# A change to a kernel

A Trainium2 kernel in raw Bass. Each change is traced through the code before it is run; then its result is given, and at the end why.

## The inputs

From the reference program:

~~~python
kernel_name = 'mk_conv_preact_d4_conv_nchw64_r2_d1e8b8'
~~~

The reference program's inputs, by name, type and shape:

~~~text
x: float32 [32, 32, 32, 32]
L0_conv_Wg: float32 [32, 8]
L0_conv_bg: float32 [8]
L0_conv_Wexp: float32 [8, 32, 32, 3, 3]
L0_conv_bexp: float32 [8, 32]
L1_conv_w_route: float32 [4, 32]
L1_conv_b_route: float32 [4]
L1_conv_w_experts: float32 [4, 32, 32, 3, 3]
L2_conv_codebook: float32 [512, 32]
L3_conv_w_grid: float32 [18, 32]
L3_conv_b_grid: float32 [18]
L3_conv_w_conv: float32 [32, 32, 3, 3]
~~~

## The kernel

This version passes the check below. Parts that the changes do not touch are left out, as marked.

~~~python
from contextlib import ExitStack
import numpy as np
import concourse.bass as bass
from concourse import mybir
ALU = mybir.AluOpType
ACT = mybir.ActivationFunctionType
AX = mybir.AxisListType
F32 = mybir.dt.float32
U32 = mybir.dt.uint32
BF16 = mybir.dt.bfloat16
F16 = mybir.dt.float16
B, C, H, W = 32, 32, 32, 32
PIX = H * W
IMG = 4
GROUPS = B // IMG
P = IMG * C
PS = 8
NV = H // PS + 1
PATCHES = NV * NV
WIN = PS + 2
G0 = NV * PS + 2
WROW = WIN * WIN
CUT = PS * WIN
E0 = 8
ROWN = NV * PS * PS
E1 = 4
G1 = W + 2
TAPS = 9
BLK = 4
# ... lines 30 to 32 left out
XW = BLK + 1
SET = IMG
HALVES = 2
HELD = 4
TURNED = 3
DENSE = 3
STRUNG = HALVES * DENSE
# ... lines 40 to 47 left out
TY = H + 1
FLATS = 4
EIGHTH = W // 4
CODES = 512
CCH = CODES // 128
TILES = PIX // 128
CHUNKS = TILES
TC = TAPS * C
PARTK = TC // 3
# ... lines 57 to 59 left out
ITEMS = PATCHES * IMG
# ... lines 61 to 66 left out
SCORE_HALVES = 20
WHOLE = float(3 << 22)
FAR = 35.0
MIDDLE = FAR * (NBLK - 1) / 2 + (H + 1) / 2
PARTS = 3
INPUTS = ["x", "Wg", "bg", "Wexp", "bexp", "w_route", "b_route", "w_mix", "codebook", "codebook_t",
          "w_grid", "b_grid", "w_conv", "ident", "gate_of", "ones",
          "code_at", "first_rank", "grid", "row_at", "column_at"]
def build(nc, A):
    ctx = ExitStack()
    with ctx:
# ... lines 78 to 81 left out
        def sem(name):
            return ctx.enter_context(nc.semaphore(name))
        ident = sb("ident_sb", [128, 128])
        spread = sb("spread", [2 * E0, 2, C])
        ones = sb("ones_sb", [128, 128])
        code_at = sb("code_at_sb", [128, CCH])
# ... lines 88 to 91 left out
        wmix = sb("wmix", [3 * C, E1, 3 * C])
        wroute = sb("wroute", [128, IMG, E1])
        broute = sb("broute", [128, E1])
        cb2 = sb("cb2", [128, CODES])
        negone = sb("negone", [C, 1])
        codes_b = sb("codes_b", [128, PARTS, CCH * C], BF16)
        wgrid = sb("wgrid", [128, IMG * 2 * TAPS])
        bgrid = sb("bgrid", [128, 2 * TAPS])
        wc = sb("wc", [PARTK, 3, C])
        row_at = sb("row_at_sb", [128, KC])
        column_at = sb("column_at_sb", [128, XW])
# ... lines 103 to 109 left out
        arena = sb("arena", [128, 2 * SLICE + IMG * KC * XW * 2 * C])
# ... lines 111 to 114 left out
        win = arena[:, 0:PATCHES * WROW].rearrange("p (n s) -> p n s", s=WROW)
# ... lines 116 to 118 left out
        wsum = sb("wsum", [128, PATCHES])
# ... lines 120 to 125 left out
        rt_t = sb("rt_t", [2 * E0, PATCHES, IMG])
        gb = sb("gb", [128, 2, PATCHES])
# ... lines 128 to 130 left out
        xp1 = sb("xp1", [128, G1 * G1])
        sm1 = sb("sm1", [128, 4, IMG, E1])
        mix = sb("mix", [3 * C, IMG, 3 * C])
        xn2_sb = sb("xn2", [128, PIX + W])
        xn2 = xn2_sb[:, 0:PIX]
        xs2 = sb("xs2", [128, 2, 128])
        onehot = sb("onehot", [128, CCH, CODES], BF16)
        diag = sb("diag", [128, IMG, 128], F16)
        spelt = sb("spelt", [128, IMG * 128], F16)
# ... lines 140 to 146 left out
        near = sb("near", [128, 2, IMG, TILES, STRUNG, XW])
# ... lines 148 to 151 left out
        lent = sb("lent", [128, SPREADS * STRUNG * 128 + 2 * IMG * KC * XW * C])
# ... lines 153 to 160 left out
        weighted = sb("weighted", [128, TURNED, CORNERS, FETCHED, C])
        codes = zs[:, 0, 0:CCH * C]
        tent = sb("tent", [128, TENTS, KC, STRUNG, 128])
        xs1 = arena[0:3 * C, 2560:2560 + IMG * H * G1].rearrange("p (i n) -> p i n", i=IMG)
# ... lines 165 to 168 left out
        strip = sb("strip", [128, HELD, DENSE * C, XW])
        samp = sb("samp", [128, TURNED, HALVES * PARTK])
        samp_t = sb("samp_t", [PARTK, SET, 3, 128])
        fin = sb("fin", [128, PIX])
        cbsq = fin[0:C, 0:CODES]
        codes_rest = fin[:, CODES:CODES + CCH * C]
        P0, P1, P2, P3, P4, P5, P6, PT = [bank(f"bank{n}") for n in range(8)]
        PO = PT[:, 384:512]
# ... lines 177 to 181 left out
        win_dram = nc.dram_tensor("windows", [IMG, C * PATCHES, WROW], F32).ap()
        sum_dram = nc.dram_tensor("window_means", [IMG, C * PATCHES], F32).ap()
        y_dram = nc.dram_tensor("y_patches", [IMG, C * PATCHES, PS * PS], F32).ap()
# ... lines 185 to 208 left out
        logit_ready = sem("logit_ready")
        diff_ready = sem("diff_ready")
        exp_ready = sem("exp_ready")
        route_ready = sem("route_ready")
        route_t = sem("route_t")
        route_t_sb = sem("route_t_sb")
        gate_done = sem("gate_done")
        gate_ready = sem("gate_ready")
        conv0_done = sem("conv0_done")
        conv0_read = sem("conv0_read")
        yc_done = sem("yc_done")
        y_out = [sem(f"y_out{i}") for i in range(IMG)]
# ... lines 221 to 227 stand in the diff
        bd_ready = sem("bd_ready")
        conv1_done = sem("conv1_done")
        x2_ready = sem("x2_ready")
        xn2_ready = sem("xn2_ready")
        staged2 = sem("staged2")
        score_done = sem("score_done")
        score_read = sem("score_read")
        code_ready = sem("code_ready")
        diag_ready = sem("diag_ready")
# ... lines 237 to 242 stand in the diff
        off_done = sem("off_done")
        cells_t = sem("cells_t")
        cells_sb = sem("cells_sb")
        rows_ready = sem("rows_ready")
        columns_ready = sem("columns_ready")
        away_ready = sem("away_ready")
        near_ready = sem("near_ready")
        xn0_ready = sem("xn0_ready")
# ... lines 251 to 255 left out
        strip_read = sem("strip_read")
# ... lines 257 to 268 left out
        samp_turned = sem("samp_turned")
# ... lines 270 to 277 left out
        for name, many in (("row0", 5), ("row1", 5), ("row2", 5), ("row3", 5), ("y", 5), ("features", 1), ("pool", 4),
                           ("mix", 2), ("conv1", 1), ("norm2", 2), ("scores", SCORE_HALVES), ("spell", 1), ("pick", 1),
                           ("norm3", 2), ("rows", 2), ("near", 3)):
            PLACE[name] = (reached, reached + many)
            reached += many
        def halves_at(g, name, first=0, end=None):
            lo, hi = PLACE[name]
            base = HALVES * GROUP_TILES * (g - 1) + lo
            return range(max(base + first, 0), max(base + (hi - lo if end is None else end), 0))
# ... lines 287 to 307 stand in the diff
        MOST = (NV - 1) * NV
        def root_at(g, n):
            if n == 0:
                return max(4 * g - 3, 0)
            return 4 * g + n + (1 if g < GROUPS - 1 else 0)
        @engines.sync
        def _(sp):
            for dst, src in (
                (ident[:], A["ident"]), (spread[:, 0, :], A["gate_of"]), (code_at[:], A["code_at"]),
# ... lines 317 to 330 left out
            def spread_rows(N):
                if N >= ALL:
# ... lines 333 to 339 left out
                sp.dma_start(zs[:, N % SPREADS, :],
                             bass.AP(src.tensor, src.offset + STRUNG * 128 * n, [[0, 128], [1, STRUNG * 128]])
                             ).then_inc(spread_in[N % SPREADS], 16)
            def load_picture(b):
# ... lines 344 to 349 left out
                for q in range(XB):
                    for k in range(KC):
                        x = BLK * (XB * k + q) + 1
                        sp.dma_start(raw[H * q:H * (q + 1), k],
                                     bass.AP(src.tensor, src.offset + 2 * C * (IMG * TX + x),
                                             [[IMG * TX * 2 * C, H], [TX * 2 * C, IMG], [1, XW * 2 * C]])
                                     ).then_inc(picture_loaded[q], 16)
            def pair_top(b):
                dst = pairs_dram[b % 2]
                for i in range(IMG):
                    sp.dma_start(bass.AP(dst.tensor, dst.offset + 2 * C * (TX * i + 1) + C,
                                         [[EIGHTH * 2 * C, 4], [2 * C, EIGHTH], [1, C]]),
                                 pairs[0:4, i, :, 0]).then_inc(top_out[b % 2], 16)
            def half(J):
                N, d = divmod(J, HALVES)
# ... lines 365 to 382 left out
                    sp.wait_ge(sliced[1], SLICED * 2 * k)
                    sp.wait_ge(sliced[2], SLICED * k)
                for i in range(IMG):
                    sp.dma_start(win_dram[i].rearrange("(c n) s -> c (n s)", c=C),
                                 win[C * i:C * (i + 1)].rearrange("p n s -> p (n s)")).then_inc(win_out[i], 16)
            def store_weights(k, h):
                sp.wait_ge(w_picked[h], 16 * k)
                sp.dma_start(w_dram[:, h, :], picked).then_inc(w_out, 16)
# ... lines 391 to 399 stand in the diff
                elif v == 0:
                    for i in range(IMG):
                        sp.wait_ge(win_out[i], 16 * (k + 1))
                    if k > 0:
                        sp.wait_ge(w_out, 16 * 2 * k)
                        sp.wait_ge(conv0_done, NV * k - 1)
                elif v == 2 and k > 0:
                    sp.wait_ge(rows_out, 16 * k)
                s = v % SLICES
                for i in range(IMG):
                    a = win_dram[i].rearrange("(p c) s -> c p s", c=C)[:, NV * v:NV * (v + 1)]
                    for dy in range(3):
                        sp.dma_start(xs0[s][C * dy:C * (dy + 1), i], a[:, :, dy * WIN:dy * WIN + CUT]
# ... lines 413 to 417 left out
            def front(g):
                k = g + 1 if g + 1 < GROUPS else None
                def at(name, first=0, end=None):
                    for J in halves_at(g, name, first, end):
                        half(J)
                full = MOST * C // PATCHES
                def y_out_rows(part, rows, n0, n1):
                    sp.wait_ge(yc_done, NV * g + rows)
                    if part == 0 and g > 0:
                        sp.wait_ge(y_in, 16 * 2 * IMG * g)
                    for i in range(IMG):
                        sp.dma_start(y_dram[i].rearrange("(p c) s -> c p s", c=C)[:, n0:n1],
                                     yc[C * i:C * (i + 1), PS * PS * n0:PS * PS * n1].rearrange(
                                         "c (p s) -> c p s", s=PS * PS)).then_inc(y_out[i], 16)
                def y_in_rows(part, c0, c1):
                    for i in range(IMG):
                        sp.wait_ge(y_out[i], 16 * (2 * g + part + 1))
                        sp.dma_start(yb[C * i + c0:C * i + c1, :],
                                     y_dram[i].rearrange("(c n) s -> c (n s)", c=C)[c0:c1]).then_inc(y_in, 16)
                at("row0", 0, 3)
                if g > 0:
                    load_slice(g, 2)
                at("row0", 3)
                load_slice(g, SLICES)
                for v in range(1, NV - 1):
                    at(f"row{v}")
                    if v + SLICES < NV:
                        load_slice(g, v + SLICES)
                    if v == 2 and k:
                        features_out(k)
# ... lines 448 to 455 stand in the diff
                if k:
                    windows(k)
                at("features")
                stack_rows(g)
                at("pool")
                at("mix")
                at("conv1")
                at("norm2")
                for t in range(TILES):
                    at("scores", beside_score(t, 0)[0], beside_score(t, IMG - 1)[1])
# ... lines 466 to 469 left out
                at("spell")
                at("pick")
                if k:
                    load_slice(k, 0)
                at("norm3")
                if k:
                    load_slice(k, 1)
                at("rows")
                at("near", 0, 1)
                load_picture(g)
                pair_top(g)
                at("near", 1)
# ... lines 482 to 491 left out
            for J in range(LEFT, HALVES * ALL):
# ... lines 493 to 497 left out
        def _(pool):
# ... lines 499 to 502 left out
            pool.dma_start(wmix[:], A["w_mix"]).then_inc(loaded_later, 16)
# ... lines 504 to 508 left out
            for r in range(3):
                pool.dma_start(wc[:, r, :], A["w_conv"][PARTK * r:PARTK * (r + 1), :]).then_inc(loaded_later, 16)
            def pick_weights(k, h):
                pool.wait_ge(expert_ready, k + 1)
                if h > 0:
                    pool.wait_ge(w_out, 16 * (2 * k - 1))
                if h == 0:
                    pool.wait_ge(conv1_done, 2 * k)
                    for i in range(IMG):
                        pool.wait_ge(win_out[i], 16 * (k + 1))
                    pool.wait_ge(sliced[0], SLICED * 2 * k)
                    pool.wait_ge(sliced[1], SLICED * 2 * k)
                    pool.wait_ge(sliced[2], SLICED * k)
                pool.indirect_dma_start(picked, None, A["Wexp"],
                                        bass.IndirectOffsetOnAxis(ap=expert[:, h:h + 1], axis=0)).then_inc(w_picked[h], 16)
            def pick_first(v):
# ... lines 525 to 529 left out
                for h in range(2):
                    at = expert[0:IMG * NV, h:h + 1] if v == 0 else first_expert[:, v, h:h + 1]
                    pool.indirect_dma_start(first_picked[h][n], None, A["Wexp"],
                                            bass.IndirectOffsetOnAxis(ap=at, axis=0)).then_inc(first_in[v], 16)
            grid0 = xp0[:].rearrange("p (h w) -> p h w", w=G0)
            def clear_edges(h):
                dst = pairs_dram[h]
                for x in (0, TX - 1):
                    pool.dma_start(bass.AP(dst.tensor, dst.offset + 2 * C * x,
# ... lines 539 to 541 left out
                for y, a in ((0, 0), (TY - 1, 1)):
                    pool.dma_start(bass.AP(dst.tensor, dst.offset + 2 * C * (IMG * TX * y + 1) + C * a,
# ... lines 544 to 546 left out
            def fetch(N, k):
                if N >= ALL:
# ... lines 549 to 561 left out
                pool.indirect_dma_start(fetched[:, N % FETCHES, k].rearrange("p q c -> p (q c)"), None,
                                        pairs_dram[b % 2],
                                        bass.IndirectOffsetOnAxis(ap=corner[:, b % 2, at:at + 1], axis=0)
                                        ).then_inc(fetched_in[N % FETCHES], 16)
            def windows(k):
# ... lines 567 to 572 left out
                for v in range(NV):
                    a = grid0[:, PS * v:PS * v + WIN, :]
                    m = pool.tensor_copy(win[:, NV * v:NV * (v + 1), :].rearrange("p n (r q) -> p n r q", q=WIN),
                                         bass.AP(a.tensor, a.offset, [a.ap[0], [PS, NV], [G0, WIN], [1, WIN]]))
                m.then_inc(win_ready, 1)
            def subtract(g):
                pool.wait_ge(columns_ready, g + 1)
                if g > 1:
                    pool.wait_ge(strip_read, HALVES * GROUP_TILES * (g - 1))
                shape = [128, IMG * TILES, STRUNG, XW]
                e = near[:, g % 2].rearrange("p i t d x -> p (i t) d x")
# ... lines 584 to 587 left out
            def add_columns(J):
                N, d = divmod(J, HALVES)
                y = strip[:, J % HELD]
                pool.wait_ge(strip_read, J + 1)
# ... lines 592 to 594 left out
                if N >= TURNED:
                    pool.wait_ge(samp_turned, N - TURNED + 1)
                pool.wait_ge(summing, 2 * by_pool(J))
                pool.tensor_tensor(samp[:, N % TURNED, PARTK * d:PARTK * (d + 1)], y[:, :, 0], y[:, :, 1], ALU.add
                                   ).then_inc(summed, 1)
            def half(J):
                N, d = divmod(J, HALVES)
                if d == 1:
                    fetch(N + FETCHES, 0)
                if J > 0 and added_by_pool(J - 1):
# ... lines 605 to 613 left out
            for g in range(GROUPS):
                k = g + 1 if g + 1 < GROUPS else None
                def at(name, first=0, end=None):
                    for J in halves_at(g, name, first, end):
                        half(J)
                for v in range(NV - 1):
                    at(f"row{v}")
                at("y", 0, 2)
                if k:
                    windows(k)
# ... lines 624 to 636 stand in the diff
                if g == 0:
                    for N in range(FETCHES):
                        for n in range(FETCHED):
                            fetch(N, n)
            for J in range(LEFT, HALVES * ALL):
                half(J)
        @engines.scalar
        def _(act):
            def load_x(k):
# ... lines 646 to 657 left out
            def copy_samples(N):
                act.wait_ge(samp_turned, N + 1)
                act.copy(samp_t[:, N % SET], PT[0:PARTK, 0:384].rearrange("p (r n) -> p r n", r=3)).then_inc(samp_sb, 1)
            def make_tent(N, piece):
                if N >= ALL:
                    return
                if piece == 0:
                    act.wait_ge(spread_in[N % SPREADS], 16 * (N // SPREADS + 1))
                    if N >= TENTS:
                        act.wait_ge(strip_done, HALVES * (N - TENTS + 1))
# ... lines 668 to 674 left out
            def order_picture(b, i):
# ... lines 676 to 680 left out
                if b > 1:
                    act.wait_ge(strip_done, HALVES * (GROUP_TILES * (b - 1) - IMG + i + 1))
                act.copy(picture[:, b % 2, i].rearrange("p k (c x) -> p k c x", c=C),
                         raw[:, :, i].rearrange("p k (x y c) -> p k y c x", x=XW, y=2)[:, :, 0]).then_inc(picture_ready, 1)
            def half(J):
                N, d = divmod(J, HALVES)
# ... lines 687 to 716 left out
            def front(g):
                k = g + 1 if g + 1 < GROUPS else None
                def at(name, first=0, end=None):
                    for J in halves_at(g, name, first, end):
                        half(J)
                if k and k >= KEPT:
                    load_x(k)
                at("row0", 0, 3)
                if k:
                    root(k, 0)
                at("row0", 3)
                for v in range(1, NV - 1):
# ... lines 729 to 743 stand in the diff
                    n = IMG * (TILES * g + t) + i
                    if n >= IMG:
                        act.wait_ge(score_done, n - IMG + 1)
                    act.copy(xs2[2 * C * (i % 2):2 * C * (i % 2) + C, i // 2, :], xn2[C * i:C * (i + 1), 128 * t:128 * (t + 1)]).then_inc(staged2, 1)
                def spell(t):
                    act.wait_ge(code_ready, TILES * g + t + 1)
                    if TILES * g + t > 0:
                        act.wait_ge(spelt_done, TILES * g + t)
                    for i in range(IMG):
                        m = act.activation(diag[:, i, :], ident_h[:], ACT.Copy, scale=code_f[:, t % 2, i:i + 1])
                    m.then_inc(diag_ready, 1)
                def copy_spelt(t):
# ... lines 756 to 764 stand in the diff
                        if t < TILES - 1:
                            stage(t + 1, i)
                        at("scores", *beside_score(t, i))
                        if i == 0 and t > 0:
                            spell(t - 1)
                        if i == 1 and t > 0:
                            copy_spelt(t - 1)
                spell(TILES - 1)
                at("spell")
                copy_spelt(TILES - 1)
                at("pick")
                root(g, 3)
                at("norm3")
# ... lines 778 to 780 left out
                for m in range(FLATS):
                    act.wait_ge(cells_t, FLATS * g + m + 1)
# ... lines 783 to 785 left out
                act.wait_ge(cells_sb, FLATS * (g + 1))
# ... lines 787 to 791 left out
                for r in range(4):
                    act.dma_start(bass.AP(dst.tensor, dst.offset + 2 * C * (IMG * TX + EIGHTH * r + 1),
                                          [[IMG * TX * 2 * C, H], [TX * 2 * C, IMG], [1, EIGHTH * 2 * C]]),
                                  pairs[r:128:4].rearrange("p i n y c -> p i (n y c)")).then_inc(pairs_out[g % 2], 16)
                at("rows", 0, 1)
                at("rows", 1)
# ... lines 798 to 802 left out
                at("near", 0, 1)
                act.wait_ge(away_ready, g + 1)
                e = near[:, g % 2].rearrange("p i t d x -> p (i t d x)")
# ... lines 806 to 808 left out
                at("near", 1)
# ... lines 810 to 829 left out
            for J in range(LEFT, HALVES * ALL):
                half(J)
            copy_samples(ALL - 2)
            copy_samples(ALL - 1)
            copy_result(ALL // SET - 1)
        @engines.vector
        def _(dve):
            def x_of(g):
                return kept[:, g % KEPT, :]
            def stat(src, h):
                dve.bn_stats(stats[:, h, :], src[:, h * 512:(h + 1) * 512])
            def norm(g, n, src, dst):
                for h in range(2):
                    if n == 0 or (n > 1 and h > 0):
                        stat(src, h)
                dve.drain()
                dve.bn_aggr(mv[:], stats[:])
                dve.drain()
                dve.tensor_scalar(ve[:], mv[:, 1:2], EPS, None, ALU.add).then_inc(var_ready, 1)
                dve.wait_ge(sd_ready, root_at(g, n) + 1)
                dve.reciprocal(nr[:, 0:1], sd[:])
                dve.drain()
                dve.tensor_tensor(nr[:, 1:2], ve[:], nr[:, 0:1], ALU.mult)
                dve.drain()
                dve.tensor_scalar(nr[:, 2:3], nr[:, 1:2], sd[:], 0.5, ALU.add, ALU.mult)
                dve.drain()
                dve.reciprocal(nr[:, 3:4], nr[:, 2:3])
                dve.drain()
                return dve.tensor_scalar(dst, src if len(dst.shape) == 2 else src.rearrange("p (h w) -> p h w", w=W),
                                         mv[:, 0:1], nr[:, 3:4], ALU.subtract, ALU.mult)
# ... lines 860 to 866 left out
            def prepare():
                for t in (xp1[:], xs2[:], cb2[C:2 * C, :], cb2[2 * C:, :], xn2_sb[:, PIX:]):
# ... lines 869 to 875 left out
                dve.tensor_copy(ident_h[:], ident[:])
# ... lines 877 to 889 left out
                dve.tensor_scalar(cb2[0:C, :], cb2[0:C, :], 2.0, None, ALU.mult)
                dve.drain()
                dve.tensor_copy(cb2[2 * C:4 * C, :], cb2[0:2 * C, :])
            def half(J):
                N, d = divmod(J, HALVES)
                b, n = divmod(N, GROUP_TILES)
                t, i = divmod(n, IMG)
                if n == 0 and d == 0:
# ... lines 898 to 906 stand in the diff
                dve.tensor_tensor(y, STRIPS[J % 3][:, 0:DENSE * XW * C].rearrange("p (d c x) -> p d c x", d=DENSE, c=C),
                                  w.broadcast_to([128, DENSE, C, XW]), ALU.mult).then_inc(strip_read, 1)
                if d == 0:
                    at = FETCHED * (TILES * i + t)
                    w = share[:, b % 2, at:at + FETCHED].rearrange("p k x y -> p k (x y)").unsqueeze(3)
                    dve.wait_ge(fetched_in[N % FETCHES], 16 * FETCHED * (N // FETCHES + 1))
                    if N >= TURNED:
# ... lines 914 to 920 stand in the diff
                    dve.tensor_reduce(samp[:, N % TURNED, PARTK * d:PARTK * (d + 1)], strip[:, J % HELD], AX.X, ALU.add
                                      ).then_inc(samp_ready, 1)
                if n == 3 and d == 1 and b > 0:
                    add_x(b - 1, 1)
                if n == 19 and d == 1:
                    add_x(b, 0)
            def corners(g, at):
                dve.tensor_scalar(floors[:], at, 0.5, WHOLE, ALU.subtract, ALU.add)
# ... lines 929 to 953 left out
            def normalise(k):
# ... lines 955 to 957 left out
                norm(k, 0, x_of(k), grid0[:, 1:H + 1, 1:W + 1]).then_inc(xn0_ready, 1)
            def features(k):
                dve.drain()
                a = xp0[:]
                dve.tensor_reduce(rowsum, bass.AP(a.tensor, a.offset, [a.ap[0], [G0, G0], [PS, NV], [1, WIN]]),
# ... lines 963 to 965 left out
                dve.tensor_reduce(wsum[:].rearrange("p (v h) -> p v h", h=NV),
                                  bass.AP(a.tensor, a.offset, [a.ap[0], [PS * NV, NV], [1, NV], [NV, WIN]]),
# ... lines 968 to 973 left out
            def route(k):
# ... lines 975 to 980 left out
                dve.scalar_tensor_tensor(out=lg[:, 3], in0=lg[:, 0], scalar=mx[:, 0:1], in1=rank[:],
                                         op0=ALU.is_equal, op1=ALU.mult)
# ... lines 983 to 988 left out
                elif k > 1:
# ... lines 990 to 994 left out
                dve.tensor_scalar(lg[:, 4], lg[:, 3], mx[:, 1:2], None, ALU.is_equal)
# ... lines 996 to 1005 left out
            def copy_gates(k):
                dve.wait_ge(gate_done, k + 1)
                dve.tensor_copy(gb[:].rearrange("p a n -> p (a n)"), P4[:, 384:384 + 2 * PATCHES]).then_inc(gate_ready, 1)
            def front(g):
                k = g + 1 if g + 1 < GROUPS else None
                xres = x_of(g)
                def at(name, first=0, end=None):
                    for J in halves_at(g, name, first, end):
                        half(J)
                def gate(v):
                    dve.wait_ge(conv0_done, NV * g + v + 1)
                    y = yc[:, v * ROWN:(v + 1) * ROWN].rearrange("p (n s) -> p n s", s=PS * PS)
                    n = slice(NV * v, NV * (v + 1))
                    shape = [128, NV, PS * PS]
                    dve.tensor_tensor(y, PP[v % 2][:, 0:ROWN].rearrange("p (n s) -> p n s", s=PS * PS),
# ... lines 1021 to 1039 left out
                for v in range(H // PS):
                    x = xres[:, PS * W * v:PS * W * (v + 1)].rearrange("p (r h q) -> p r h q", r=PS, q=PS)
                    y = yb[:, ROWN * v:ROWN * v + PS * PS * (W // PS)].rearrange("p (h r q) -> p r h q", r=PS, q=PS)
                    dve.tensor_tensor(x, x, y, ALU.add)
                dve.drain()
                grid1 = xp1[:].rearrange("p (h w) -> p h w", w=G1)[:, 1:H + 1, 1:W + 1]
                if g > 0:
                    dve.wait_ge(conv1_done, 2 * g)
                for h in range(2):
                    stat(xres, h)
                at("pool", 0, 1)
                norm(g, 1, xres, grid1).then_inc(xn1_ready, 1)
# ... lines 1052 to 1060 left out
                dve.tensor_tensor(sm1[:, 1], P0[:, 0:IMG * E1].rearrange("p (i e) -> p i e", e=E1),
                                  broute[:].unsqueeze(1).broadcast_to([128, IMG, E1]), ALU.add).then_inc(z_ready, 1)
# ... lines 1063 to 1068 left out
                for e in range(E1):
# ... lines 1070 to 1076 left out
                    if e == 1:
                        at("pool", 4)
                    dve.drain()
                m.then_inc(bd_ready, 1)
                at("mix")
                if k:
                    route(k)
                def second_residual(h):
                    dve.wait_ge(conv1_done, 2 * g + h + 1)
# ... lines 1086 to 1101 stand in the diff
                    dve.wait_ge(score_done, n + 1)
                    dve.max(top[:, i, :], SCORES[n % 2][:, :])
                    dve.drain()
                    dve.max_index(code[:, i, :], top[:, i, :], SCORES[n % 2][:, :]).then_inc(score_read, 1)
                def compare(t):
# ... lines 1107 to 1113 stand in the diff
                    c = slice(512 * h, 512 * (h + 1))
                    dve.wait_ge(q_done, TILES * g + 4 * (h + 1))
                    dve.tensor_tensor(q2[:, c], P4[:, :], xn2[:, c], ALU.subtract).then_inc(q_read, 1)
                    dve.drain()
                    dve.tensor_tensor(q2[:, c], q2[:, c], xn2[:, c], ALU.add)
                    dve.drain()
                    dve.tensor_tensor(xres[:, c], xres[:, c], q2[:, c], ALU.add)
                    dve.drain()
                for t in range(TILES):
                    for i in range(IMG):
# ... lines 1124 to 1129 left out
                        at("scores", *beside_score(t, i))
                        if i == 2 and t > 0:
                            compare(t - 1)
# ... lines 1133 to 1136 left out
                    if t == 5:
                        residual(0)
                        stat(xres, 0)
                at("spell")
                compare(TILES - 1)
                at("pick")
                residual(1)
                norm(g, 3, xres, xn2).then_inc(xn3_ready, 1)
                at("norm3")
# ... lines 1146 to 1179 left out
                at("rows")
                corners(g, every[:, :, :, STRUNG:TAPS])
                at("near")
# ... lines 1183 to 1193 left out
            for J in range(LEFT, HALVES * ALL):
# ... lines 1195 to 1197 left out
        def _(pe):
# ... lines 1199 to 1203 left out
                                      start=(r == 0), stop=(r == 2))
                m.then_inc(conv3_done, 1)
            def turn_samples(N):
                if by_dve(HALVES * N + 1) > 0:
                    pe.wait_ge(samp_ready, by_dve(HALVES * N + 1))
                if by_pool(HALVES * N + 1) > 0:
                    pe.wait_ge(summed, by_pool(HALVES * N + 1))
                pe.wait_ge(weighed, N + 1)
                if N > 0:
# ... lines 1213 to 1221 stand in the diff
                m.then_inc(samp_turned, 1)
            def strips(N, d):
                b, i, j = N // GROUP_TILES, N % IMG, HALVES * N + d
                if d == 0:
                    pe.wait_ge(tent_ready, N + 1)
                    pe.wait_ge(picture_ready, IMG * b + i + 1)
                if j >= 3:
                    pe.wait_ge(strip_read, j - 2)
                for e in range(DENSE):
                    for c in range(KC):
                        m = pe.matmul(STRIPS[j % 3][:, XW * C * e:XW * C * (e + 1)],
# ... lines 1233 to 1235 left out
            def half(J):
                N, d = divmod(J, HALVES)
# ... lines 1238 to 1242 left out
            def features(k):
# ... lines 1244 to 1246 left out
                else:
                    pe.wait_ge(cells_sb, FLATS * (k - 1))
                pe.transpose(P4[0:C, 128:128 + ITEMS], feat[:], ident[0:ITEMS, 0:ITEMS]).then_inc(feat_turned, 1)
# ... lines 1250 to 1252 left out
            def turn_route(k):
                pe.wait_ge(route_ready, k + 1)
                pe.transpose(P4[0:2 * E0, 256:256 + ITEMS], lg[:, 4:6].rearrange("p a e -> p (a e)"),
                             ident[0:ITEMS, 0:ITEMS]).then_inc(route_t, 1)
            def spread_gates(k):
                pe.wait_ge(route_t_sb, k + 1)
                for a in range(2):
                    for i in range(IMG):
                        m = pe.matmul(P4[C * i:C * (i + 1), 384 + PATCHES * a:384 + PATCHES * (a + 1)], spread[:, a, :],
                                      rt_t[:, :, i], start=True, stop=True)
                m.then_inc(gate_done, 1)
            def front(g):
                k = g + 1 if g + 1 < GROUPS else None
                def at(name, first=0, end=None):
                    for J in halves_at(g, name, first, end):
                        half(J)
                def conv(v):
# ... lines 1270 to 1275 left out
                    for n in range(NV):
                        for dx in range(3):
                            for i in range(IMG):
                                a = xs0[s][:, i, n, dx:CUT]
                                a = bass.AP(a.tensor, a.offset, [a.ap[0], [WIN, PS], [1, PS]])
                                m = pe.matmul(PP[v % 2][C * i:C * (i + 1), PS * PS * n:PS * PS * (n + 1)],
                                              w0[s][:, n, i, dx, :], a, start=(dx == 0), stop=(dx == 2))
                    m.then_inc(conv0_done, 1)
                for v in range(NV - 1):
                    conv(v)
                    at(f"row{v}")
                conv(NV - 1)
                at("y")
                if k:
                    features(k)
# ... lines 1291 to 1303 stand in the diff
                for h in range(2):
                    for dx in range(3):
                        for i in range(IMG):
                            m = pe.matmul(PP[1 + h][C * i:C * (i + 1), :], mix[:, i, C * dx:C * (dx + 1)],
# ... lines 1308 to 1315 stand in the diff
                    n = IMG * (TILES * g + t) + i
                    pe.wait_ge(staged2, n + 1)
                    if n >= 2:
                        pe.wait_ge(score_read, n - 1)
                    half = slice(2 * C * (i % 2), 2 * C * (i % 2 + 1))
                    pe.matmul(SCORES[n % 2][:, :], xs2[half, i // 2, :], cb2[half, :], start=True, stop=True
                              ).then_inc(score_done, 1)
                def spell(t):
                    pe.wait_ge(diag_ready, TILES * g + t + 1)
                    if TILES * g + t > 0:
                        pe.wait_ge(spelt_sb, TILES * g + t)
                    pe.matmul(P2[:, :], ones_h[:], diag[:].rearrange("p i n -> p (i n)"), start=True, stop=True
# ... lines 1328 to 1333 stand in the diff
                        pe.wait_ge(q_read, 2 * g + t // 4)
                    for c in range(CCH):
                        for part in range(PARTS):
                            for i in range(IMG):
                                m = pe.matmul(P4[C * i:C * (i + 1), 128 * (t % 4):128 * (t % 4 + 1)],
                                              codes_b[:, part, C * c:C * (c + 1)], onehot[:, c, 128 * i:128 * (i + 1)],
                                              start=(c == 0 and part == 0), stop=(c == CCH - 1 and part == PARTS - 1))
                    m.then_inc(q_done, 1)
                for t in range(TILES):
                    for i in range(IMG):
                        if i % 2 == 0:
                            scores(t, i)
                            scores(t, i + 1)
                        at("scores", *beside_score(t, i))
                        if i == 0 and t > 1:
                            pick_code(t - 2)
                        if i == 1 and t > 0:
                            spell(t - 1)
# ... lines 1352 to 1356 left out
                at("spell")
                spell(TILES - 1)
                at("pick")
                pick_code(TILES - 1)
                at("norm3")
                pe.wait_ge(xn3_ready, g + 1)
                ht = TILES // 2
                for t in range(TILES):
                    n = IMG * 2 * TAPS
                    m = pe.matmul(PP[t // ht][:, n * (t % ht):n * (t % ht + 1)],
                                  xn2[:, 128 * t:128 * (t + 1)], wgrid[:], start=True, stop=True)
                m.then_inc(off_done, 1)
                for f in range(FLATS):
                    if f >= 2:
                        pe.wait_ge(cells_sb, FLATS * g + f - 1)
                    for n in range(4):
                        first = W * (f // 2) + 4 * (f % 2) + n
                        m = pe.transpose(CELLS[f % 2][:, 128 * n:128 * (n + 1)],
                                         xn2_sb[:, first:first + EIGHTH * 127 + 1:EIGHTH], ident[:])
                    m.then_inc(cells_t, 1)
                at("rows")
                pe.wait_ge(rows_ready, g + 1)
                zt = z[:].rearrange("p t i d -> p (t i d)")
                for m in range(ZCUTS):
                    last = pe.transpose(P0[0:96, 128 * m:128 * (m + 1)], zt[:, 96 * m:96 * (m + 1)], ident[:])
                last.then_inc(rows_turned, 1)
                at("near")
# ... lines 1384 to 1391 left out
            for J in range(LEFT, HALVES * ALL):
                half(J)
            turn_samples(ALL - 2)
            turn_samples(ALL - 1)
            convolve(ALL // SET - 1)
LOADS = 16 * (11 + IMG)
LOADS_LATER = 16 * (IMG + 5 + 3)
def constants():
# ... lines 1400 to 1411 left out
    return {
        "ident": np.eye(128, dtype=f),
        "gate_of": gate,
        "ones": np.ones((128, 128), f),
        "code_at": np.arange(CODES, dtype=f).reshape(CCH, 128).T,
        "first_rank": np.tile(np.arange(E0, 0, -1, dtype=f), (ITEMS, 1)),
        "grid": grid.reshape(128, 2, TILES * TAPS),
        "row_at": np.stack([MIDDLE - (np.arange(128, dtype=f) % H + 1) - FAR * (XB * c + np.arange(128) // H)
                            for c in range(KC)], 1).astype(f),
        "column_at": np.arange(1, XW + 1, dtype=f),
    }
def kernel(**inputs):
    import concourse.bacc as bacc
    from concourse.bass_utils import run_bass_kernel_spmd
    a = {k: np.asarray(v) for k, v in inputs.items()}
    arrays = {
        "x": a["x"].reshape(B * C, PIX),
        "Wg": a["L0_conv_Wg"],
        "bg": a["L0_conv_bg"],
        "Wexp": a["L0_conv_Wexp"].transpose(0, 3, 2, 4, 1).reshape(2 * E0, PICK),
# ... lines 1432 to 1438 stand in the diff
        "b_grid": a["L3_conv_b_grid"],
        "w_conv": a["L3_conv_w_conv"].transpose(2, 3, 1, 0).reshape(TC, C),
    }
    arrays.update(constants())
    arrays = {f"in_{k}": np.ascontiguousarray(v) for k, v in arrays.items()}
    nc = bacc.Bacc("TRN2", target_bir_lowering=False, num_devices=1)
    aps = {k: nc.dram_tensor(f"in_{k}", arrays[f"in_{k}"].shape, mybir.dt.from_np(arrays[f"in_{k}"].dtype),
                             kind="ExternalInput").ap() for k in INPUTS}
# ... lines 1447 to 1449 left out
    return r.results[0]["out"].reshape(B, C, H, W)
~~~

## The check

Each version is built for the chip and then run in the instruction-level simulator with its race detector on. The run must end, and the outputs must be finite and agree with the reference within bounds. A version can fail by a data race, a semaphore race, a deadlock, NaN or inf, wrong values, a read of memory that it has not written, or a refusal by the build. The simulator fills memory that was never written with NaN and refuses most reads of bytes that still belong to an earlier tile.

## Change 1, to the kernel above

~~~diff
--- before.py
+++ after.py
@@ -221,7 +221,7 @@
         y_in = sem("y_in")
         pooled = sem("pooled")
         xn1_ready = sem("xn1_ready")
-        stacked = [sem(f"stacked{n}") for n in range(2)]
+        stacked = sem("stacked")
         rlog_ready = sem("rlog_ready")
         z_ready = sem("z_ready")
         ez_ready = sem("ez_ready")
@@ -237,6 +237,7 @@
         spelt_done = sem("spelt_done")
         spelt_sb = sem("spelt_sb")
         onehot_ready = sem("onehot_ready")
+        onehot_later = sem("onehot_later")
         q_done = sem("q_done")
         q_read = sem("q_read")
         xn3_ready = sem("xn3_ready")
@@ -287,21 +288,20 @@
         ALL = GROUPS * GROUP_TILES
         LEFT = HALVES * (ALL - GROUP_TILES) - SHIFT
         ON_POOL = {"features": (0,), "pool": (0,), "mix": (0,), "conv1": (0,), "norm2": (0,)}
-        for name in ("scores", "spell", "pick", "norm3", "rows", "near"):
-            ON_POOL[name] = (0, 1)
-        def added_by_pool(J):
-            if J >= LEFT:
-                return False
+        ON_PE = ("scores", "spell", "pick", "norm3", "rows", "near")
+        def adder(J):
             reached = (J + SHIFT) % (HALVES * GROUP_TILES) - SHIFT
             name = [name for name, (lo, hi) in PLACE.items() if lo <= reached < hi][0]
-            return J % HALVES in ON_POOL.get(name, ())
-        POOL_SUMS = [0]
-        for J in range(HALVES * ALL):
-            POOL_SUMS.append(POOL_SUMS[-1] + added_by_pool(J))
+            if J < LEFT and name in ON_PE:
+                return "pe"
+            return "pool" if J < LEFT and J % HALVES in ON_POOL.get(name, ()) else "dve"
+        ADDERS = [adder(J) for J in range(HALVES * ALL)]
+        def added_by_pool(J):
+            return ADDERS[J] == "pool"
         def by_pool(J):
-            return POOL_SUMS[J + 1]
+            return ADDERS[:J + 1].count("pool")
         def by_dve(J):
-            return J + 1 - POOL_SUMS[J + 1]
+            return ADDERS[:J + 1].count("dve")
         def beside_score(t, i):
             n = IMG * t + i
             return SCORE_HALVES * n // (IMG * TILES), SCORE_HALVES * (n + 1) // (IMG * TILES)
@@ -391,9 +391,9 @@
             def stack_rows(g):
                 sp.wait_ge(xn1_ready, g + 1)
                 for i in range(IMG):
-                    for dy in range(3):
-                        sp.dma_start(xs1[C * dy:C * (dy + 1), i], xp1[C * i:C * (i + 1), G1 * dy:G1 * (dy + H)]
-                                     ).then_inc(stacked[i // 2], 16)
+                    a = xp1[C * i:C * (i + 1), :]
+                    sp.dma_start(xs1[:, i], bass.AP(a.tensor, a.offset, [a.ap[0], [G1, 3], [1, G1 * H]])
+                                 ).then_inc(stacked, 16)
             def load_slice(k, v):
                 if v >= SLICES:
                     sp.wait_ge(conv0_done, NV * k + v - SLICES + 1)
@@ -448,8 +448,8 @@
                 y_out_rows(0, NV - 1, 0, MOST)
                 if k:
                     features_in(k)
+                y_out_rows(1, NV, MOST, PATCHES)
                 y_in_rows(0, 0, full)
-                y_out_rows(1, NV, MOST, PATCHES)
                 at("y", 0, 2)
                 y_in_rows(1, full, C)
                 at("y", 2)
@@ -624,13 +624,25 @@
                 at("y", 2)
                 for name in ("features", "pool", "mix", "conv1", "norm2"):
                     at(name)
+                def compare(t):
+                    pool.wait_ge(spelt_sb, TILES * g + t + 1)
+                    if TILES * g + t > 0:
+                        pool.wait_ge(q_done, TILES * g + t)
+                    for c in range(CCH // 2, CCH):
+                        m = pool.tensor_scalar(onehot[:, c, :], spelt[:], code_at[:, c:c + 1], None, ALU.is_equal)
+                    m.then_inc(onehot_later, 1)
                 if k:
                     pick_weights(k, 0)
-                at("scores", 0, SCORE_HALVES // 2)
-                if k:
-                    pick_weights(k, 1)
-                at("scores", SCORE_HALVES // 2)
-                for name in ("spell", "pick", "norm3", "rows"):
+                for t in range(TILES):
+                    at("scores", beside_score(t, 0)[0], beside_score(t, 1)[1])
+                    if t > 0:
+                        compare(t - 1)
+                    at("scores", beside_score(t, 2)[0], beside_score(t, IMG - 1)[1])
+                    if t == 4 and k:
+                        pick_weights(k, 1)
+                at("spell")
+                compare(TILES - 1)
+                for name in ("pick", "norm3", "rows"):
                     at(name)
                 subtract(g)
                 at("near")
@@ -729,15 +741,15 @@
                     at(f"row{v}")
                 at("y")
                 at("features")
+                at("pool", 0, 1)
                 root(g, 1)
-                at("pool", 0, 3)
+                at("pool", 1, 3)
                 act.wait_ge(z_ready, g + 1)
                 act.activation(sm1[:, 2], sm1[:, 1], ACT.Exp, scale=-1.0).then_inc(ez_ready, 1)
                 at("pool", 3)
                 at("mix")
                 if k:
                     route(k)
-                at("conv1")
                 root(g, 2)
                 act.wait_ge(xn2_ready, g + 1)
                 def stage(t, i):
@@ -756,9 +768,11 @@
                     act.wait_ge(spelt_done, TILES * g + t + 1)
                     if TILES * g + t > 0:
                         act.wait_ge(onehot_ready, TILES * g + t)
+                        act.wait_ge(onehot_later, TILES * g + t)
                     act.copy(spelt[:], P2[:, :]).then_inc(spelt_sb, 1)
                 for i in range(IMG):
                     stage(0, i)
+                at("conv1")
                 at("norm2")
                 for t in range(TILES):
                     for i in range(IMG):
@@ -898,9 +912,11 @@
                     dve.wait_ge(near_ready, b + 1)
                 dve.wait_ge(strip_done, J + 1)
                 if J >= HELD:
-                    if added_by_pool(J - HELD):
+                    if ADDERS[J - HELD] == "pool":
                         dve.wait_ge(summed, by_pool(J - HELD))
-                    elif all(added_by_pool(j) for j in range(J - HELD + 1, J)):
+                    elif ADDERS[J - HELD] == "pe":
+                        dve.wait_ge(samp_turned, (J - HELD) // HALVES + 1)
+                    elif "dve" not in ADDERS[J - HELD + 1:J]:
                         dve.drain()
                 y = strip[:, J % HELD].rearrange("p (d c) x -> p d c x", d=DENSE)
                 w = near[:, b % 2, i, t, DENSE * d:DENSE * (d + 1)].unsqueeze(2)
@@ -914,7 +930,7 @@
                         dve.wait_ge(samp_turned, N - TURNED + 1)
                     dve.tensor_tensor(weighted[:, N % TURNED].rearrange("p q k c -> p k q c"), fetched[:, N % FETCHES],
                                       w.broadcast_to([128, FETCHED, CORNERS, C]), ALU.mult).then_inc(weighed, 1)
-                if not added_by_pool(J):
+                if ADDERS[J] == "dve":
                     if N >= TURNED:
                         dve.wait_ge(samp_turned, N - TURNED + 1)
                     dve.drain()
@@ -1086,16 +1102,16 @@
                     x = xres[:, 512 * h:512 * (h + 1)]
                     dve.tensor_tensor(x, x, PP[1 + h][:, :], ALU.add).then_inc(x2_ready, 1)
                 second_residual(0)
+                dve.drain()
+                stat(xres, 0)
+                second_residual(1)
+                dve.drain()
+                if g > 0:
+                    dve.wait_ge(cells_t, FLATS * g)
+                norm(g, 2, xres, xn2).then_inc(xn2_ready, 1)
                 if k:
                     gates(k)
                 at("conv1")
-                dve.drain()
-                stat(xres, 0)
-                second_residual(1)
-                dve.drain()
-                if g > 0:
-                    dve.wait_ge(cells_t, FLATS * g)
-                norm(g, 2, xres, xn2).then_inc(xn2_ready, 1)
                 at("norm2")
                 def unit(t, i):
                     n = IMG * (TILES * g + t) + i
@@ -1107,7 +1123,7 @@
                     dve.wait_ge(spelt_sb, TILES * g + t + 1)
                     if TILES * g + t > 0:
                         dve.wait_ge(q_done, TILES * g + t)
-                    for c in range(CCH):
+                    for c in range(CCH // 2):
                         m = dve.tensor_scalar(onehot[:, c, :], spelt[:], code_at[:, c:c + 1], None, ALU.is_equal)
                     m.then_inc(onehot_ready, 1)
                 def residual(h):
@@ -1213,9 +1229,17 @@
                     pe.wait_ge(samp_sb, N)
                 if N >= SET:
                     pe.wait_ge(result_sb, N // SET)
+                if "pe" in ADDERS[HALVES * N:HALVES * (N + 1)]:
+                    pe.wait_ge(strip_read, HALVES * (N + 1))
                 for r in range(HALVES):
-                    pe.transpose(PT[0:PARTK, 128 * r:128 * (r + 1)], samp[:, N % TURNED, PARTK * r:PARTK * (r + 1)],
-                                 ident[:])
+                    J = HALVES * N + r
+                    if ADDERS[J] == "pe":
+                        for x in range(XW):
+                            pe.matmul(PT[0:PARTK, 128 * r:128 * (r + 1)], strip[:, J % HELD, :, x], ident[:],
+                                      start=(x == 0), stop=(x == XW - 1), is_transpose=True)
+                    else:
+                        pe.transpose(PT[0:PARTK, 128 * r:128 * (r + 1)], samp[:, N % TURNED, PARTK * r:PARTK * (r + 1)],
+                                     ident[:])
                 for q in range(CORNERS):
                     m = pe.matmul(PT[0:PARTK, 256:384], weighted[:, N % TURNED, q].rearrange("p k c -> p (k c)"), ident[:],
                                   start=(q == 0), stop=(q == CORNERS - 1), is_transpose=True)
@@ -1291,13 +1315,13 @@
                 at("features")
                 if k:
                     weigh_features(k)
-                at("pool")
+                at("pool", 0, 2)
                 pe.wait_ge(pooled, g + 1)
                 pe.matmul(P0[:, 0:IMG * E1], ones[:], sm1[:, 3].rearrange("p i e -> p (i e)"), start=True, stop=True).then_inc(rlog_ready, 1)
+                at("pool", 2)
                 at("mix")
                 pe.wait_ge(bd_ready, g + 1)
-                for n in range(2):
-                    pe.wait_ge(stacked[n], 16 * 6 * (g + 1))
+                pe.wait_ge(stacked, 16 * IMG * (g + 1))
                 if g > 0:
                     pe.wait_ge(cells_sb, FLATS * g)
                 grid1 = xs1.rearrange("p i (h w) -> p i h w", w=G1)
@@ -1308,8 +1332,7 @@
                                           grid1[:, i, H // 2 * h:H // 2 * (h + 1), dx:dx + W],
                                           start=(dx == 0), stop=(dx == 2))
                     m.then_inc(conv1_done, 1)
-                    if h == 0:
-                        at("conv1")
+                at("conv1")
                 at("norm2")
                 pe.wait_ge(x2_ready, 2 * (g + 1))
                 def scores(t, i):
@@ -1328,6 +1351,7 @@
                               ).then_inc(spelt_done, 1)
                 def pick_code(t):
                     pe.wait_ge(onehot_ready, TILES * g + t + 1)
+                    pe.wait_ge(onehot_later, TILES * g + t + 1)
                     if t == 0 and k:
                         pe.wait_ge(gate_ready, k + 1)
                     if t % 4 == 0 and 2 * g + t // 4 > 0:
@@ -1432,7 +1456,7 @@
         "bexp": a["L0_conv_bexp"],
         "w_route": a["L1_conv_w_route"].T,
         "b_route": a["L1_conv_b_route"],
-        "w_mix": a["L1_conv_w_experts"].transpose(3, 2, 0, 4, 1).reshape(3 * C, E1, 3 * C),
+        "w_mix": a["L1_conv_w_experts"].transpose(2, 3, 0, 4, 1).reshape(3 * C, E1, 3 * C),
         "codebook": a["L2_conv_codebook"],
         "codebook_t": a["L2_conv_codebook"].T,
         "w_grid": a["L3_conv_w_grid"].T,
~~~

### Trace

1. The hunks, in order.
 - Semaphores: `stacked` becomes one semaphore instead of two, and `onehot_later` is added.
 - `ADDERS` replaces `POOL_SUMS`, with a third adder "pe" in scores through near.
 - `stack_rows`: one DMA per image instead of three, into `xs1[:, i]`.
 - sync: `y_out_rows(1, NV, MOST, PATCHES)` moves above `y_in_rows(0, 0, full)`; buffers `yc`, `y_dram`, `yb`, semaphores `y_out[i]`, `y_in`.
 - gpsimd: a `compare(t)` on `onehot[:, 2:4]`; `pick_weights(k, 1)` moves to t == 4.
 - scalar: `root(g, 1)` and the conv1 half move; `copy_spelt` waits also on `onehot_later`.
 - vector: the strip slot wait gains a "pe" branch, the reduce is conditional on "dve", `norm(g, 2)` moves above `gates(k)`, and `compare` is halved.
 - tensor: `turn_samples` sums strips by accumulating transposes into `PT`; the rlog matmul, the conv1 half and the `stacked` wait change; `pick_code` gains a wait.
 - host: `w_mix` is transposed (2,3,0,4,1).

2. Semaphores. `stacked` loses one and `onehot_later` adds one, so the number is unchanged. Per group, four DMAs add 4·16 = 64, and the wait is `16 * IMG * (g + 1)`: 64 at g = 0, 128 at g = 1, 512 at g = 7. Each wait asks for the full total. The next group's DMAs follow `xn1_ready`, whose grid write waits `conv1_done`, 2*g, which comes after the tensor engine passed this wait. No partial count can meet it.

3. Do the new stacked rows land where `w_mix` expects them? The source is `[a.ap[0], [G1, 3], [1, G1 * H]]`: 32 partitions, 3 rows, 1088 elements. The last element read is 2·34 + 1087 = 1155, and a row holds 34·34 = 1156, so it stays inside. The order is c, dy, so destination partition 3c + dy. The weight's leading axes go from (kh, c) to (c, kh), giving 3c + kh. They match, and the sum over partitions is unchanged. The two shapes, [96, 1088] and [32, 3, 1088], hold the same 104448 elements; whether the builder insists on equal ranks is not shown, so no finding is made of it.

4. `ADDERS`. The place counts add up to 25 + 1 + 4 + 2 + 1 + 2 + 20 + 1 + 1 + 2 + 2 + 3 = 64 = HALVES * GROUP_TILES, so every J finds a name. `by_pool` and `by_dve` count up to and including J as before. A pool half that ends norm2 is still added by the next gpsimd `half`, since scores are still called there. Closed.

5. sync, y rows. The lines now run:
 `y_out_rows(0, NV - 1, 0, MOST)`, then `y_out_rows(1, NV, MOST, PATCHES)`, then `y_in_rows(0, 0, full)`.
 Each y_out call does `.then_inc(y_out[i], 16)` once per image, and `y_in_rows` waits `sp.wait_ge(y_out[i], 16 * (2 * g + part + 1))`.
 At g = 0, part 0: the wait is 16. Before it, two DMAs per image have been issued, both on `y_out[i]`, together worth 32. Does anything between them wait for the first DMA's completion? `y_out_rows(1, ...)` waits only `yc_done` >= 5, a vector-engine count. It does not wait on `y_out`. The `features_in(k)` between them has its body left out, but that call stands unchanged in the diff, and the printed wait for part 0 is now after both issues.
 In the old order the part 0 wait stood before the second issue, so only the first DMA could meet 16.

6. Can the value 16 be met wrongly? The Trainium skill's page "DMA: Bandwidth & Descriptors" says that a DMA's 16 comes as separate increments from engines that finish independently, that on the sync queue unused engines' shares are posted at once, and that two DMAs in flight on one semaphore let a wait pass before the earlier one has landed. Part 0 may have given 10 and part 1 six. The wait then passes.
 The read that follows covers channels 0 to full = 20·32 // 25 = 25 of `y_dram[i]`, i.e. flat blocks 0 to 624, all written by part 0 (blocks 0 to 639). Unlanded part 0 bytes would be read. The issue order on one queue does not order them: the same page says a later DMA may finish while an earlier one has not.
 At a middle group, g = 3, the wait is 112 with 96 from earlier groups: again any 16 of the 32 new ones meet it. At g = 7 the wait is 240 out of 256, the same. The part 1 wait, 32 at g = 0, is a full total and is sound. So the part 0 wait can be met by different increments, in every group.

7. gpsimd `compare`. It writes `onehot[:, 2]` and `onehot[:, 3]`; vector writes 0 and 1. `pick_code(t)` waits both counts at 8g + t + 1. Overwriting waits `q_done` 8g + t, i.e. the previous pick. `spelt` is rewritten only after both counts reach 8g + t. All operands are in SBUF, so no PSUM rule is touched. The `code_at` load is ordered indirectly, through `spelt_sb` and the chain back to vector's use; the loading waits are partly left out. Closed on the printed lines.

8. Tensor sums. `strip[:, J % HELD, :, x]` is [128, 96] with five steps x, accumulated into `PT[0:96, 128r:...]` with start at x = 0 and stop at x = 4. Each group finishes before the next start, so clearing the bank's bits harms nothing pending. The form with `is_transpose=True` and fp32 is that of the `weighted` lines beside it. The write precedes through `strip_read` >= 2(N + 1).
 The slot is rewritten after `samp_turned` >= (J - 4)//2 + 1, i.e. turn N - 2 for J = 2N. Can that wait stall? The tail turns ALL - 2 and ALL - 1 separately, so the loop turns with a lag of about two tiles. Whether turn N - 2 sits in the first or second half of N is left out. If in the second, vector's half at a score unit could wait for a tensor half behind later scores. This stays undecided.

9. Moved halves. Tensor, vector and scalar all now have conv1's half after both conv1 matmul halves; scalar has it after `stage(0, i)`, which waits `xn2_ready`, made by vector before its own half. Scalar's `root(g, 1)` follows the first pool half, as vector's norm follows `at("pool", 0, 1)`. The tensor engine now needs `pooled` before pool half 2; the line that raises it is left out, so no finding.
 `stat(xres, 0)`, `second_residual(1)` and the norm keep their drains.

10. Weighing. The fault that the printed lines establish is step 5: two DMAs in flight on `y_out[i]`, with an intermediate wait of 16 * (2g + 1). It exists at g = 0 already and on every schedule, since nothing orders the second DMA's increments after that wait. The unread bytes in `y_dram` are its consequence, but the semaphore is the first thing to be caught. A stall from step 8 and a refusal from step 3 are only possible. The forecast is a semaphore race on `y_out`.

Verdict before the run: it fails with a semaphore race (chance of passing: 6 in 100).

### Result

The version failed with a semaphore race.

~~~text
SemaphoreRace: SP (I-158) waits for semaphore $150 y_out0 >= 16, which can be met by SP (I-146) (incremented it to 16) and also by SP (I-153) (incremented it to 32): on hardware the wait may pass after either.
~~~

## Trying a fix

Steps 5 and 6 found this: I-146 and I-153 are the part 0 and part 1 stores on `y_out0`, I-158 the part 0 wait at g = 0. A full-total wait cures all four `y_out` semaphores, keeping the stores early and adding no semaphore.

~~~diff
--- before.py
+++ after.py
@@ -432,5 +432,5 @@
                 def y_in_rows(part, c0, c1):
                     for i in range(IMG):
-                        sp.wait_ge(y_out[i], 16 * (2 * g + part + 1))
+                        sp.wait_ge(y_out[i], 16 * 2 * (g + 1))
                         sp.dma_start(yb[C * i + c0:C * i + c1, :],
                                      y_dram[i].rearrange("(c n) s -> c (n s)", c=C)[c0:c1]).then_inc(y_in, 16)
~~~

Both stores of an image add 32 per group, so 32 * (g + 1) needs every increment issued so far; the next group's stores are issued after this wait on the same queue. Part 0 now waits for part 1's store too, which is already issued, so no new stall follows. What remains is what this race may have hidden: the strip slot wait of step 8 and the DMA shapes of step 3, both resting on parts not printed. A pass is more likely than not. Chance of passing: 77 in 100.

The patched version passed the check.

The run confirms the full-total wait; no chip run was made. It cures the fault for all four images in every group, but adds more order than needed: the part 0 read now also waits for part 1's store to land, so that overlap is given up. Both stores still precede the reads, as the change wanted. The wait in the second `y_in_rows` call is now redundant, and its `part` goes unused. The stall and shape risks did not appear. The race could not have hidden a refusal by the build over the shapes of step 3: a version is built before it is run, and the race was reported in the run.

## Why change 1 failed

The passing kernel had the same shared semaphore and the same wait. There, part 0's wait came before part 1's DMA was issued, so only part 0 could meet it.

The rule is that a threshold names a DMA only when no other increment in flight can fill it; the Trainium skill's page "DMA: Bandwidth & Descriptors" says the same of two DMAs on one semaphore. A chip could therefore read `y_dram` before part 0 has landed (not run).

The trace in hindsight. The forecast was right, and steps 5 and 6 decided it.

Step 9 is false in "`stage(0, i)`, which waits `xn2_ready`": that wait stands before `def stage`, and the wait printed inside it is on `score_done`. The order argued there still holds.

Steps 3, 8 and 9 left open the DMA ranks, a possible stall over strip slots, and the unseen raise of `pooled`. The patched version keeps these lines and passes, so the build and simulator accept them. Step 7 rested partly on left-out load waits.

To carry over. When a DMA is moved ahead of a wait on a semaphore that it also raises, recount what is in flight at that wait: unless the moved DMA's increments are ordered after those that the wait counts, a threshold below the full total no longer names one DMA.
